# A change to a kernel

A Trainium2 kernel in raw Bass. Each change is traced through the code before it is run; then its result is given, and at the end why.

## The inputs

From the reference program:

~~~python
kernel_name = 'mk_adj_preln_d2_adj_r2_a67b18'
~~~

The reference program's inputs, by name, type and shape:

~~~text
x: float32 [4096, 128]
adj: float32 [4096, 4096]
L0_gnn_embed: float32 [128, 128]
L0_gnn_layer: float32 [256, 128]
L0_gnn_embed_bias: float32 [128]
L0_gnn_layer_bias: float32 [128]
L1_gnn_beta1: float32 [1]
L1_gnn_beta2: float32 [1]
~~~

## The kernel

This version passes the check below. Parts that the changes do not touch are left out, as marked.

~~~python
import numpy as np
import concourse.bass as bass
import concourse.mybir as mybir
from contextlib import ExitStack
def build(nc, x, adj, adj_t, embed, layer, embed_bias, layer_bias, beta1, beta2, out):
    f32, f16, i32 = mybir.dt.float32, mybir.dt.float16, mybir.dt.int32
    ACT, ALU, AX = mybir.ActivationFunctionType, mybir.AluOpType, mybir.AxisListType
    ts, ds = bass.ts, bass.ds
    N, F = x.shape
    P = 128
    NB = N // P
    CH = 512
    CB = CH // P
    NC = N // CH
    TB = 4
    NT = NB // TB
    SB = 2
    NS = NB // SB
    ER = 2
    LAG = 4
    AW = 2 * F + 1
    HB = NB // 2
    EPS, MAX_TANH, LN_EPS, NORM_EPS, LEAK = 1e-7, 1.0 - 1e-6, 1e-5, 1e-12, 0.3
    TINY = 1e-30
    FS = 256.0
    P_LOG = 15 * float(np.log(2.0))
    BETA_MAX = 4.0
    SERIES = 0.25
    ctx = ExitStack()
    with ctx:
        def sb(name, shape, dt=f32):
            return ctx.enter_context(nc.sbuf_tensor(name, shape, dt))
        def sem(name):
            return ctx.enter_context(nc.semaphore(name))
        ring = sb("ring", [P, NT, TB, CH])
        x_sb = sb("x_sb", [P, NB, F])
        h_all = sb("h_all", [P, max(NB * F, LAG * SB * CH)])
        h_sb = h_all[:, 0:NB * F].rearrange("p (b f) -> p b f", f=F)
# ... lines 39 to 41 left out
        v_sb = set1[:, 0:NB * F].rearrange("p (b f) -> p b f", f=F)
        h1_sb = set1[:, NB * F:2 * NB * F].rearrange("p (b f) -> p b f", f=F)
# ... lines 44 to 48 left out
        work = sb("work", [P, (ER + LAG) * SB * CH])
# ... lines 50 to 52 left out
        scr_a = work[:, 0:NB * F].rearrange("p (b f) -> p b f", f=F)
        scr_b = xt0[:, :, :].rearrange("p s n -> p (s n)").bitcast(f32)[:, 0:NB * F].rearrange("p (b f) -> p b f", f=F)
# ... lines 55 to 60 left out
        at_sb = accs[:, :, :].rearrange("p b w -> p (b w)")[:, 0:CH]
        at_sq = accs[:, :, :].rearrange("p b w -> p (b w)")[:, CH:2 * CH]
        w1 = sb("w1", [F, 2 * F])
        w2 = sb("w2", [F, F])
        eb = sb("eb", [P, F])
        lb = sb("lb", [P, F])
        bsq = sb("bsq", [P, F])
        y2 = sb("y2", [P, 2])
        beta = sb("beta", [P, 2])
        beta_abs = sb("beta_abs", [P, 2])
        beta_big = sb("beta_big", [P, 2], i32)
        beta_scale = sb("beta_scale", [P, 2])
        beta_bias = sb("beta_bias", [P, 2])
        beta_sign = sb("beta_sign", [P, 2])
        beta_nsign = sb("beta_nsign", [P, 2])
        p_log = sb("p_log", [P, 1])
        ident = sb("ident", [P, P])
        ones = sb("ones", [P, P])
        ones_h = sb("ones_h", [P, P], f16)
        small = sb("small", [P, 16, HB])
        hh = sb("hh", [P, NB])
        zero = sb("zero", [P, CB])
        neg_t = sb("neg_t", [NB, P])
        neg_rows = sb("neg_rows", [NB, CB, P])
        stats = sb("stats", [P, CB, 6])
        mean_var = sb("mean_var", [P, CB, 2])
        ext = sb("ext", [P, NB])
        ext8 = sb("ext8", [P, NC])
        s_ps = ctx.enter_context(nc.psum_tensor("s_ps", [P, 2, SB * CH], f32))
        acc_ps = ctx.enter_context(nc.psum_tensor("acc_ps", [P, CB, 512], f32))
        g_ps = s_ps[:, 0, 0:CH].rearrange("p (b f) -> p b f", f=F)
        h1_ps = s_ps[:, 0, CH:2 * CH].rearrange("p (b f) -> p b f", f=F)
        w_ps = s_ps[:, 0, 0:CH].rearrange("p (b f) -> p b f", f=F)
        xt_ps = s_ps[:, 1, 0:CH]
        ht_ps = acc_ps[:, 3, :]
        n_ps = acc_ps[:, 2, 0:CB]
        x_in = [sem(f"x_in{i}") for i in range(2)]
        weights_in = sem("weights_in")
        consts_made = sem("consts_made")
        tile_in = [sem(f"tile_in{k}") for k in range(NT)]
        agg_tiles = sem("agg_tiles")
        vec = sem("vec")
        asked = sem("asked")
        told = sem("told")
        flags = sem("flags")
        mean_made = sem("mean_made")
        h_ready = sem("h_ready")
        ht_done = sem("ht_done")
        ht_copied = sem("ht_copied")
        gh_done = sem("gh_done")
        g_copied = sem("g_copied")
        h1_copied = sem("h1_copied")
        v_ready = sem("v_ready")
        at_ready = sem("at_ready")
        w_done = sem("w_done")
        w_read = sem("w_read")
        xn_ready = [sem(f"xn_ready{i}") for i in range(2)]
        xt_done = [sem(f"xt_done{i}") for i in range(2)]
        xt_hi = [sem(f"xt_hi{i}") for i in range(2)]
        xt_lo = [sem(f"xt_lo{i}") for i in range(2)]
# ... lines 121 to 141 left out
        x_v = x.rearrange("(b p) f -> p b f", p=P)
        out_v = out.rearrange("(b p) f -> p b f", p=P)
        adj_v = adj.rearrange("(b p) j -> b p j", p=P)
        def wait(eng, s, value):
            if not isinstance(value, int) or value > 0:
                eng.wait_ge(s, value)
        class Chain:
            def __init__(self, eng, s):
                self.eng, self.s, self.base, self.n = eng, s, 0, 0
            def __call__(self, ins):
                ins.then_inc(self.s, 1)
                self.n += 1
                self.eng.wait_ge(self.s, self.base + self.n)
        def over_f(ap):
            return ap.unsqueeze(2).to_broadcast([P, ap.shape[1], F])
        def over_b(ap, b):
            return ap.unsqueeze(1).to_broadcast([P, b, F])
        ASKS_CHUNK = 6
        ASKS_ROWS = (3, 1)
        block = ctx.enter_context(nc.Block())
        @block.sync
        def _(sp):
            for i in range(2):
                sp.dma_start(x_sb[:, ts(i, HB), :], x_v[:, ts(i, HB), :]).then_inc(x_in[i], 16)
            def load(k, c):
                sp.dma_start(ring[:, k, :, :], adj_tiles[k, :, :, ds(c * CH, CH)]).then_inc(tile_in[k], 16)
            for k in range(NT):
                load(k, 0)
            with sp.Fori(1, NC) as c:
                for k in range(NT):
                    sp.wait_ge(agg_tiles, (c - 1) * NT + (k + 1))
                    load(k, c)
            for la in range(2):
                for k in range(NT):
                    if la == 0:
                        sp.wait_ge(agg_tiles, (NC - 1) * NT + (k + 1))
                    else:
                        sp.wait_ge(mask_done[0], (NC - 1) * NS + 2 * k + 2)
                    load(k, 0)
                with sp.Fori(1, NC) as c:
                    for k in range(NT):
                        sp.wait_ge(mask_done[la], (c - 1) * NS + (2 * k + 2))
                        load(k, c)
        @block.gpsimd
        def _(pool):
            pool.memset(ident[:, :], 0.0).then_inc(consts_made, 1)
            pool.memset(ones[:, :], 1.0).then_inc(consts_made, 1)
            pool.memset(ones_h[:, :], 1.0).then_inc(consts_made, 1)
            pool.memset(src[0][:, :, 2 * F:AW], FS).then_inc(consts_made, 1)
            pool.memset(p_log[:, :], P_LOG).then_inc(consts_made, 1)
            pool.wait_ge(consts_made, 5)
            pool.affine_select(out=ident[:, :], in_=ident[:, :], compare_op=ALU.not_equal, fill=1.0,
                               base=0, pattern=[[-1, P]], channel_multiplier=1).then_inc(consts_made, 1)
            pool.wait_ge(xn_ready[0], NC)
            pool.wait_ge(agg_tiles, NC * NT)
            pool.memset(src[1][:, :, 2 * F:AW], FS).then_inc(consts_made, 1)
            pool.wait_ge(flags, 1)
            for la in range(2):
                with pool.If(pool.value_load(beta_big[0:1, la:la + 1]) != 0):
                    if la == 0:
                        pool.wait_ge(xt_lo[0], NC)
                    else:
                        pool.wait_ge(pl_done[0], NC * NS)
                        pool.wait_ge(ph_done[0], NC * NS)
                    pool.dma_start(adj_rows, adj_v[0, :, :]).then_inc(rows_in[la], 16)
                    with pool.Fori(1, NB) as b:
                        pool.wait_ge(rows_used[la], b)
                        pool.dma_start(adj_rows, adj_v[ds(b, 1), :, :].rearrange("o p j -> p (o j)"))\
                            .then_inc(rows_in[la], 16)
            with pool.Fori(0, NC) as c:
                pool.wait_ge(out_ready, c + 1)
                pool.dma_start(out_v[:, ds(c * CB, CB), :], x_sb[:, ds(c * CB, CB), :]).then_inc(stored, 16)
            pool.wait_ge(stored, 16 * NC)
        @block.tensor
        def _(pe):
            pe.wait_ge(consts_made, 6)
            pe.wait_ge(weights_in, 16 * 7)
            for r in range(NC):
                pe.wait_ge(h_ready, 1 + r // (NC // 2))
                wait(pe, ht_copied, r)
                for b in range(CB):
                    last = nc.tensor.transpose(ht_ps[:, ts(b, P)], h_sb[:, r * CB + b, :], ident[:, :])
                last.then_inc(ht_done, 1)
                pe.wait_ge(ht_copied, r + 1)
                wait(pe, g_copied, r)
                wait(pe, h1_copied, r)
                for b in range(CB):
                    nc.tensor.matmul(g_ps[:, b, :], at_sb[:, ts(b, P)], w1[:, 0:F], start=True, stop=True)
                    last = nc.tensor.matmul(h1_ps[:, b, :], at_sb[:, ts(b, P)], w1[:, F:2 * F],
                                            start=True, stop=True)
                last.then_inc(gh_done, 1)
            def layer_product():
                for b in range(CB):
                    nc.tensor.matmul(w_ps[:, b, :], at_sb[:, ts(b, P)], w2[:, :], start=True, stop=True)
                for b in range(CB):
                    last = nc.tensor.matmul(n_ps[:, b:b + 1], at_sq[:, ts(b, P)], ones[:, 0:1],
                                            start=True, stop=True)
                last.then_inc(w_done, 1)
            def transposes(la, out_ps):
                for b in range(CB):
                    last = nc.tensor.transpose(out_ps[:, ts(b, P)], t3[:, b, :], ident[:, :])
                last.then_inc(xt_done[la], 1)
            def aggregate(c, parity, prev, prev2):
                agg = acc_ps[:, parity, :]
                for k in range(NT):
                    pe.wait_ge(tile_in[k], 16 * c + 16)
                    if prev2 and k == 0:
                        pe.wait_ge(at_ready, c - 1)
                    for b in range(TB):
                        jb = k * TB + b
                        if not prev and jb % HB == 0:
                            pe.wait_ge(v_ready, 1 + jb // HB)
                        last = nc.tensor.matmul(agg, v_sb[:, jb, :], ring[:, k, b, :],
                                                start=jb == 0, stop=jb == NB - 1)
                    last.then_inc(agg_tiles, 1)
                    if prev and k == 0:
                        pe.wait_ge(at_ready, c)
                        wait(pe, w_read, c - 1)
                        layer_product()
                    if prev2 and k == 3:
                        pe.wait_ge(xn_ready[0], c - 1)
                        transposes(0, xt_ps)
            aggregate(0, 0, False, False)
            aggregate(1, 1, True, False)
# ... lines 266 to 275 left out
            HI, LO = 0, 1
            PAIRS = ((HI, HI), (HI, LO), (LO, HI))
            def scores(la, c, t, shifted):
                slot_free = clamped[la] if shifted else exp_done[la]
                wait(pe, slot_free, c * NS + (t - 1))
                if shifted and t == 0:
                    pe.wait_ge(shift_ready[la], c + 1)
                for u in range(SB):
# ... lines 284 to 287 left out
                    if shifted:
                        last = nc.tensor.matmul(o, ones[0:NB, :], neg_rows[:, :, :].rearrange("b c p -> b (c p)"),
                                                start=False, stop=True)
                last.then_inc(s_done[la], 1)
            def weighted_sum(la, c, t):
                pe.wait_ge(pl_done[la], c * NS + (t + 1))
                if t == 0:
                    wait(pe, acc_out[la], c)
                for u in range(SB):
                    jb = t * SB + u
                    for b in range(CB):
# ... lines 299 to 301 left out
                        last = nc.tensor.matmul(acc_ps[:, b, F:AW], pl_ring[:, t % LAG, col],
                                                src[la][:, jb, F:AW], start=False, stop=jb == NB - 1)
                last.then_inc(pv_done[la], 1)
            def row_maxima(la):
                def block_row(b):
                    for j in range(NC):
                        wait(pe, sm_read[la], b * NC + j)
                        for n, (p, q) in enumerate(PAIRS):
                            last = nc.tensor.matmul(s_ps[:, 0, 0:CH], xt[la][:, p, ds(b * P, P)],
                                                    xt[la][:, q, ts(j, CH)], start=n == 0, stop=n == 2)
                        last.then_inc(sm_done[la], 1)
                block_row(0)
                with pe.Fori(1, NB) as b:
                    block_row(b)
                pe.wait_ge(neg_ready[la], 1)
                nc.tensor.transpose(s_ps[0:NB, 1, 0:P], ext[:, :], ident[:, :]).then_inc(neg_done[la], 1)
                pe.wait_ge(neg_ready[la], 2)
            def chunk(la, c, first, shifted):
                for t in range(NS):
# ... lines 321 to 325 left out
                    if first and t == LAG - 1:
                        for jb in range(NB):
                            last = nc.tensor.matmul(acc_ps[:, 0, 0:AW], ones_h[:, :], src[la][:, jb, :],
                                                    start=jb == 0, stop=jb == NB - 1)
                        last.then_inc(sums_done[la], 1)
                        pe.wait_ge(sums_out[la], 1)
                if la == 0 and not first:
                    pe.wait_ge(clamped[la] if shifted else exp_done[la], c * NS + (NS - 1))
                    pe.wait_ge(xn_ready[1], c)
                    transposes(1, s_ps[:, 0, 0:CH])
# ... lines 336 to 338 left out
            def attention(la, shifted):
                if shifted:
                    row_maxima(la)
                chunk(la, 0, True, shifted)
                with pe.Fori(1, NC) as c:
                    chunk(la, c, False, shifted)
                for t in range(1, LAG):
                    weighted_sum(la, NC - 1, NS - LAG + t)
                if la == 0:
                    pe.wait_ge(xn_ready[1], NC)
                    transposes(1, s_ps[:, 0, 0:CH])
# ... lines 350 to 358 left out
        def _(act):
            for dst, s in ((w1[:, 0:F], embed), (w1[:, F:2 * F], layer[0:F, :]), (w2[:, :], layer[F:2 * F, :]),
# ... lines 361 to 363 left out
                           (beta[:, 1:2], beta2.rearrange("(a f) -> a f", a=1).to_broadcast([P, 1]))):
                act.dma_start(dst, s).then_inc(weights_in, 16)
            asks = [0, 0]
            def on(func, dst, s, **kw):
                asks[1] += 1
                act.wait_ge(asked, asks[0] + asks[1])
                nc.scalar.activation(dst, s, func, **kw).then_inc(told, 1)
            def log_terms(z, plus, minus):
                on(ACT.Ln, plus, z, bias=1.0)
                on(ACT.Ln, minus, z, bias=1.0, scale=-1.0)
            def sm(i, w):
                return small[:, i, 0:w]
            for i in range(2):
                on(ACT.Square, scr_b[:, ts(i, HB), :], scr_a[:, ts(i, HB), :])
            for i in range(2):
                on(ACT.Square, scr_b[:, ts(i, HB), :], h_sb[:, ts(i, HB), :])
            for r in range(NC):
                act.wait_ge(ht_done, r + 1)
                wait(act, gh_done, r)
                nc.scalar.activation(at_sb, ht_ps, ACT.Copy).then_inc(ht_copied, 1)
                act.wait_ge(gh_done, r + 1)
                nc.scalar.activation(h1_sb[:, ts(r, CB), :], h1_ps, ACT.Copy).then_inc(h1_copied, 1)
            for i in range(2):
                log_terms(sm(4, HB), sm(5, HB), sm(6, HB))
                on(ACT.Square, scr_b[:, ts(i, HB), :], scr_a[:, ts(i, HB), :])
                on(ACT.Tanh, sm(5, HB), sm(4, HB))
                on(ACT.Square, scr_b[:, ts(i, HB), :], scr_a[:, ts(i, HB), :])
                log_terms(sm(4, HB), sm(5, HB), sm(6, HB))
            start = asks[1]
            def split_columns(la, c, ps):
                act.wait_ge(xt_done[la], c + 1)
                nc.scalar.activation(xt[la][:, 0, ds(c * CH, CH)], ps, ACT.Copy).then_inc(xt_hi[la], 1)
            def gnn_chunk(c, parity, first):
                act.wait_ge(agg_tiles, c * NT + NT)
                if first:
                    act.wait_ge(gh_done, NC)
                else:
                    act.wait_ge(w_done, c)
                nc.scalar.activation(at_sq, acc_ps[:, parity, :], ACT.Square)
                nc.scalar.activation(at_sb, acc_ps[:, parity, :], ACT.Copy).then_inc(at_ready, 1)
                on(ACT.Tanh, sm(5, CB), sm(4, CB))
                log_terms(sm(4, CB), sm(5, CB), sm(6, CB))
# ... lines 406 to 410 left out
            def turn(c, parity, first):
                asks[0], asks[1] = c * ASKS_CHUNK + start, 0
                gnn_chunk(c, parity, first)
                assert asks[1] == ASKS_CHUNK
# ... lines 415 to 421 left out
            def exps(la, c, t, shifted):
                if shifted:
                    act.wait_ge(clamped[la], c * NS + (t + 1))
                    nc.scalar.activation(e_ring[:, t % ER, :], e_ring[:, t % ER, :], ACT.Exp,
                                         bias=p_log[:, 0:1]).then_inc(exp_done[la], 1)
                    return
                act.wait_ge(s_done[la], c * NS + (t + 1))
                wait(act, mask_done[la], c * NS + (t + 1 - ER))
                nc.scalar.activation(e_ring[:, t % ER, :], s_ps[:, t % 2, :], ACT.Exp,
                                     bias=beta_bias[:, la:la + 1], scale=beta_scale[:, la:la + 1])\
                    .then_inc(exp_done[la], 1)
            def p_hi(la, c, t):
                act.wait_ge(mask_done[la], c * NS + (t + 1))
                wait(act, pv_done[la], c * NS + (t + 1 - LAG))
                nc.scalar.activation(ph_ring[:, t % LAG, :], m_ring[:, t % LAG, :], ACT.Copy)\
                    .then_inc(ph_done[la], 1)
            def sums_leave(la, c):
                act.wait_ge(pv_done[la], c * NS + NS)
                nc.scalar.activation(accs[:, :, :], acc_ps[:, :, 0:AW], ACT.Copy).then_inc(acc_out[la], 1)
            def ask_of(la, c, n):
                act.wait_ge(asked, c * ASKS_ROWS[la] + (asks_la[la] + n + 1))
            def averages(la, c):
                ask_of(la, c, 0)
                for b in range(CB):
                    last = nc.scalar.activation(t1[:, b, :], t2[:, b, :], ACT.Copy, scale=small[:, 0, b:b + 1])
                last.then_inc(told, 1)
            def squares(c):
                ask_of(0, c, 1)
                for b in range(CB):
                    last = nc.scalar.activation(t2[:, b, :], t1[:, b, :], ACT.Square,
                                                accum_out=small[:, 2, b:b + 1])
                last.then_inc(told, 1)
            def rows_hi(c):
                nc.scalar.activation(src[1][:, ds(c * CB, CB), F:2 * F], t1[:, :, :], ACT.Copy, scale=FS)\
                    .then_inc(told, 1)
            def normalised(c):
                ask_of(0, c, 2)
                for b in range(CB):
                    last = nc.scalar.activation(t3[:, b, :], t1[:, b, :], ACT.Copy, scale=small[:, 1, b:b + 1])
                last.then_inc(xn_ready[1], 1)
            def chunk(la, c, first, shifted):
                for t in range(NS):
# ... lines 464 to 474 left out
                    if first and t == LAG - 1:
                        act.wait_ge(sums_done[la], 1)
                        nc.scalar.activation(fallback[:, :], acc_ps[:, 0, 0:AW], ACT.Copy).then_inc(sums_out[la], 1)
                    if not first and t == LAG:
                        averages(la, c - 1)
# ... lines 480 to 483 left out
            def attention(la, shifted):
                chunk(la, 0, True, shifted)
                with act.Fori(1, NC) as c:
                    chunk(la, c, False, shifted)
                p_hi(la, NC - 1, NS - 1)
                sums_leave(la, NC - 1)
                averages(la, NC - 1)
                if la == 0:
                    squares(NC - 1)
                    rows_hi(NC - 1)
                    normalised(NC - 1)
                    split_columns(1, NC - 1, s_ps[:, 0, 0:CH])
            asks_la = [asks_gnn, asks_gnn + NC * ASKS_ROWS[0]]
            act.wait_ge(flags, 1)
            for la in range(2):
                with act.If(act.value_load(beta_big[0:1, la:la + 1]) == 0):
# ... lines 500 to 503 left out
        def _(dve):
            step = Chain(dve, vec)
            answers, asks = [0, 0], [0]
            V = nc.vector
            def ask(ins, n=1):
                ins.then_inc(asked, n)
                asks[0] += n
                dve.wait_ge(asked, answers[0] + asks[0])
            def answered(n=1):
                answers[1] += n
                dve.wait_ge(told, answers[0] + answers[1])
            def sm(i, w):
                return small[:, i, 0:w]
            def total(dst, s):
                step(V.tensor_reduce(dst, s, axis=AX.X, op=ALU.add))
            def inv_sqrt(y, v, t):
                step(V.tensor_scalar(y.bitcast(i32), v.bitcast(i32), 1, None, ALU.logical_shift_right))
                step(V.tensor_scalar(y.bitcast(i32), y.bitcast(i32), -1.0, float(0x5F3759DF), ALU.mult, ALU.add))
                for _ in range(3):
                    step(V.tensor_tensor(t, y, y, ALU.mult))
                    step(V.scalar_tensor_tensor(t, t, -0.5, v, ALU.mult, ALU.mult))
                    step(V.scalar_tensor_tensor(y, t, 1.5, y, ALU.add, ALU.mult))
            def norm(n, rn, squares, eps, w):
                v, t = sm(14, w), sm(15, w)
                step(V.tensor_scalar(v, squares, TINY, None, ALU.max))
                inv_sqrt(rn, v, t)
                V.tensor_tensor(n, rn, v, ALU.mult)
                step(V.tensor_scalar(rn, rn, 1.0 / eps, None, ALU.min))
                step(V.tensor_scalar(n, n, eps, None, ALU.max))
            def atanh_over(c, n, rn, w):
                z, lp, lm, u, s = (sm(i, w) for i in (4, 5, 6, 7, 8))
                ask(V.tensor_scalar(z, n, MAX_TANH, None, ALU.min), 2)
                step(V.tensor_tensor(u, z, z, ALU.mult))
                step(V.tensor_scalar(s, u, 1.0 / 13, None, ALU.mult))
                for k in (11, 9, 7, 5, 3):
                    step(V.scalar_tensor_tensor(s, s, 1.0 / k, u, ALU.add, ALU.mult))
                step(V.scalar_tensor_tensor(s, s, 1.0, z, ALU.add, ALU.mult))
                answered(2)
                step(V.tensor_tensor(lp, lp, lm, ALU.subtract))
                step(V.scalar_tensor_tensor(s, lp, -0.5, s, ALU.mult, ALU.add))
                step(V.tensor_scalar(u, z, SERIES, None, ALU.is_lt))
                step(V.tensor_tensor(s, s, u, ALU.mult))
                step(V.scalar_tensor_tensor(s, lp, 0.5, s, ALU.mult, ALU.add))
                step(V.tensor_tensor(c, s, rn, ALU.mult))
            def product_scalars(nw, c, gb, ww, y, w):
                z, th, al, xy, x2 = (sm(i, w) for i in (4, 5, 11, 12, 13))
                step(V.tensor_tensor(z, nw, c, ALU.mult))
                ask(V.tensor_scalar(z, z, EPS, None, ALU.max))
                step(V.reciprocal(al, z))
                step(V.tensor_tensor(al, al, c, ALU.mult))
                answered()
                step(V.tensor_tensor(al, al, th, ALU.mult))
                V.tensor_tensor(xy, al, gb, ALU.mult)
                step(V.tensor_tensor(x2, al, al, ALU.mult))
                V.tensor_scalar(xy, xy, 2.0, 1.0, ALU.mult, ALU.add)
                step(V.tensor_tensor(x2, x2, ww, ALU.mult))
                step(V.scalar_tensor_tensor(gb, x2, y, xy, ALU.mult, ALU.add))
                step(V.tensor_scalar(gb, gb, EPS, None, ALU.max))
                V.scalar_tensor_tensor(xy, xy, y, al, ALU.add, ALU.mult)
                step(V.reciprocal(gb, gb))
                V.tensor_scalar(x2, x2, -1.0, 1.0, ALU.mult, ALU.add)
                step(V.tensor_tensor(xy, xy, gb, ALU.mult))
                step(V.tensor_tensor(x2, x2, gb, ALU.mult))
            def gnn_product(dst, w_in, scr, c, bias, y, w):
                gb, ww, xy, x2 = (sm(i, w) for i in (9, 10, 12, 13))
                answered()
                total(ww, scr)
                step(V.tensor_tensor(scr, w_in, over_b(bias, w), ALU.mult))
                total(gb, scr)
                norm(sm(4, w), sm(5, w), ww, TINY, w)
                step(V.tensor_copy(sm(11, w), sm(4, w)))
                product_scalars(sm(11, w), c, gb, ww, y, w)
                step(V.tensor_tensor(scr, over_b(bias, w), over_f(x2), ALU.mult))
                step(V.tensor_tensor(dst, w_in, over_f(xy), ALU.mult))
                step(V.tensor_tensor(dst, dst, scr, ALU.add))
            dve.wait_ge(weights_in, 16 * 7)
            for i, b in enumerate((eb, lb)):
                step(V.tensor_tensor(bsq[:, :], b[:, :], b[:, :], ALU.mult))
                total(y2[:, i:i + 1], bsq[:, :])
            step(V.tensor_scalar(beta_nsign[:, :], beta[:, :], -1.0, None, ALU.mult))
            step(V.tensor_tensor(beta_abs[:, :], beta[:, :], beta_nsign[:, :], ALU.max))
            step(V.tensor_scalar(beta_scale[:, :], beta[:, :], 1.0 / FS ** 2, None, ALU.mult))
            step(V.tensor_scalar(beta_bias[:, :], beta_abs[:, :], -1.0, P_LOG, ALU.mult, ALU.add))
            step(V.tensor_scalar(beta_sign[:, :], beta[:, :], 0.0, None, ALU.is_ge))
            step(V.tensor_scalar(beta_sign[:, :], beta_sign[:, :], 2.0, -1.0, ALU.mult, ALU.add))
            step(V.tensor_scalar(beta_nsign[:, :], beta_sign[:, :], -1.0, None, ALU.mult))
            V.tensor_scalar(beta_big[:, :], beta_abs[:, :], BETA_MAX, None, ALU.is_gt).then_inc(flags, 1)
            half = [ts(i, HB) for i in range(2)]
            for i in range(2):
                dve.wait_ge(x_in[i], 16)
                total(sm(i, HB), x_sb[:, half[i], :])
                step(V.tensor_scalar(sm(i, HB), sm(i, HB), 1.0 / F, None, ALU.mult))
                ask(V.tensor_tensor(scr_a[:, half[i], :], x_sb[:, half[i], :], over_f(sm(i, HB)), ALU.subtract))
            for i in range(2):
                answered()
                total(sm(i, HB), scr_b[:, half[i], :])
                step(V.tensor_scalar(sm(i, HB), sm(i, HB), 1.0 / F, LN_EPS, ALU.mult, ALU.add))
                inv_sqrt(sm(2, HB), sm(i, HB), sm(3, HB))
                ask(V.scalar_tensor_tensor(h_sb[:, half[i], :], scr_a[:, half[i], :], 0.0, over_f(sm(2, HB)),
                                           ALU.max, ALU.mult))
                V.tensor_copy(sm(3, HB), sm(2, HB)).then_inc(h_ready, 1)
            for i in range(2):
                answered()
                total(hh[:, half[i]], scr_b[:, half[i], :])
            for r in range(NC):
                dve.wait_ge(gh_done, r + 1)
                V.tensor_copy(scr_a[:, ts(r, CB), :], g_ps).then_inc(g_copied, 1)
            dve.wait_ge(g_copied, NC)
            for i in range(2):
                g = scr_a[:, half[i], :]
                norm(sm(0, HB), sm(1, HB), hh[:, half[i]], EPS, HB)
                atanh_over(sm(2, HB), sm(0, HB), sm(1, HB), HB)
                ask(V.tensor_copy(sm(3, HB), sm(2, HB)))
                gnn_product(g, g, scr_b[:, half[i], :], sm(3, HB), eb[:, :], y2[:, 0:1], HB)
                ask(V.tensor_copy(sm(3, HB), sm(2, HB)))
                answered()
                total(sm(3, HB), scr_b[:, half[i], :])
                norm(sm(0, HB), sm(1, HB), sm(3, HB), EPS, HB)
                atanh_over(sm(2, HB), sm(0, HB), sm(1, HB), HB)
                V.tensor_tensor(v_sb[:, half[i], :], g, over_f(sm(2, HB)), ALU.mult).then_inc(v_ready, 1)
            assert asks[0] == answers[1]
            start = answers[1]
            steps_start = step.n
            def split_columns(la, c, ps):
                dve.wait_ge(xt_hi[la], c + 1)
                V.tensor_tensor(xt[la][:, 1, ds(c * CH, CH)], ps, xt[la][:, 0, ds(c * CH, CH)], ALU.subtract)\
                    .then_inc(xt_lo[la], 1)
            def gnn_chunk(c, first):
                rows = ds(c * CB, CB)
                both, squares = slice(CB, 2 * CB), small[:, 2, 0:2 * CB]
                dve.wait_ge(w_done, c + 1)
                norm(sm(4, CB), sm(1, CB), n_ps, EPS, CB)
# ... lines 636 to 651 left out
                step(ins)
                V.tensor_copy(sm(10, CB), small[:, 2, both]).then_inc(w_read, 1)
                dve.wait_ge(w_read, c + 1)
                step(V.tensor_tensor(small[:, 2, 0:CB], sm(7, CB), hh[:, rows], ALU.add))
# ... lines 656 to 663 left out
                for b in range(CB):
                    ins = V.scalar_tensor_tensor(t1[:, b, :], t1[:, b, :], small[:, 12, b:b + 1], t2[:, b, :],
                                                 ALU.mult, ALU.add)
                step(ins)
                ask(V.tensor_tensor(t1[:, :, :], x_sb[:, rows, :], t1[:, :, :], ALU.add))
                for b in range(CB):
                    ins = V.bn_stats(stats[:, b, :], t1[:, b, :])
                step(ins)
                V.memset(sm(0, CB), 0.0)
                for b in range(CB):
                    ins = V.bn_aggr(mean_var[:, b, :], stats[:, b, :])
                step(ins)
                V.tensor_scalar(small[:, 2, 0:CB], mean_var[:, :, 1], LN_EPS, None, ALU.add)
                for b in range(CB):
                    ins = V.tensor_scalar(t2[:, b, :], t1[:, b, :], mean_var[:, b, 0:1], None, ALU.subtract)
                step(ins)
                for b in range(CB):
                    ins = V.scalar_tensor_tensor(t3[:, b, :], t2[:, b, :], 0.0, t2[:, b, :], ALU.max, ALU.mult,
                                                 accum_out=small[:, 2, CB + b:CB + b + 1])
                step(ins)
                step(V.tensor_scalar(squares, squares, TINY, None, ALU.max))
                inv_sqrt(sm(1, 2 * CB), squares, sm(3, 2 * CB))
                for b in range(CB):
                    ins = V.tensor_scalar(t2[:, b, :], t2[:, b, :], 0.0, small[:, 1, b:b + 1], ALU.max, ALU.mult)
                ask(ins)
# ... lines 689 to 698 left out
            STEPS = 80
            def gnn_turn(c, first):
                step.base, step.n = c * STEPS + steps_start, 0
                answers[0], answers[1], asks[0] = c * ASKS_CHUNK + start, 0, 0
                gnn_chunk(c, first)
                assert step.n == STEPS and answers[1] == ASKS_CHUNK, (step.n, answers[1])
# ... lines 705 to 711 left out
            def clamp(la, c, t):
                dve.wait_ge(s_done[la], c * NS + (t + 1))
                wait(dve, mask_done[la], c * NS + (t + 1 - ER))
                V.tensor_scalar(e_ring[:, t % ER, :], s_ps[:, t % 2, :], beta_scale[:, la:la + 1], 0.0,
                                ALU.mult, ALU.min).then_inc(clamped[la], 1)
            def mask(la, c, t):
                k, half_tile = t * SB // TB, t * SB % TB
                dve.wait_ge(exp_done[la], c * NS + (t + 1))
                if half_tile == 0:
                    dve.wait_ge(tile_in[k], 16 * c + (tile_base[la] + 16))
                wait(dve, pl_done[la], c * NS + (t + 1 - LAG))
                V.scalar_tensor_tensor(m_ring[:, t % LAG, :], ring[:, k, half_tile:half_tile + SB, :]
                                       .rearrange("p b i -> p (b i)"), 0.0, e_ring[:, t % ER, :],
                                       ALU.is_gt, ALU.mult).then_inc(mask_done[la], 1)
            def p_lo(la, c, t):
                dve.wait_ge(ph_done[la], c * NS + (t + 1))
                wait(dve, pv_done[la], c * NS + (t + 1 - LAG))
                V.tensor_tensor(pl_ring[:, t % LAG, :], m_ring[:, t % LAG, :], ph_ring[:, t % LAG, :],
                                ALU.subtract).then_inc(pl_done[la], 1)
            def averages(la, c):
                step.base, step.n = c * ROWS[la] + steps_la[la], 0
                den = accs[:, :, 2 * F]
                dve.wait_ge(acc_out[la], c + 1)
                V.tensor_scalar(zero[:, :], den, 0.0, None, ALU.is_equal)
                step(V.tensor_scalar(sm(1, CB), den, TINY, None, ALU.max))
                step(V.reciprocal(sm(0, CB), sm(1, CB)))
                V.tensor_tensor(t2[:, :, :], accs[:, :, 0:F], accs[:, :, F:2 * F], ALU.add).then_inc(asked, 1)
            def leaky(la, c):
                dve.wait_ge(told, c * TOLD_ROWS[la] + (told_la[la] + 1))
# ... lines 741 to 747 left out
                else:
                    step(ins)
                    rows = ds(c * CB, CB)
                    V.tensor_tensor(x_sb[:, rows, :], x_sb[:, rows, :], t1[:, :, :], ALU.add).then_inc(out_ready, 1)
            def rows_lo(c):
                rows = ds(c * CB, CB)
                dve.wait_ge(told, c * TOLD_ROWS[0] + (told_la[0] + 3))
                V.scalar_tensor_tensor(src[1][:, rows, 0:F], t1[:, :, :], FS, src[1][:, rows, F:2 * F],
                                       ALU.mult, ALU.subtract)
            NORM_PARTS = 13
# ... lines 758 to 781 left out
            ROWS = (3 + NORM_PARTS - 1, 4)
            TOLD_ROWS = (3, 1)
# ... lines 784 to 819 left out
            def shift_rows(la, c):
                wait(dve, s_done[la], c * NS)
                V.tensor_tensor(neg_rows[:, :, :], neg_t[:, :].unsqueeze(1).to_broadcast([NB, CB, P]),
                                ident[0:NB, ds(c * CB, CB)].unsqueeze(2).to_broadcast([NB, CB, P]),
                                ALU.mult).then_inc(shift_ready[la], 1)
# ... lines 825 to 867 left out
def kernel(x, adj, L0_gnn_embed, L0_gnn_layer, L0_gnn_embed_bias, L0_gnn_layer_bias, L1_gnn_beta1, L1_gnn_beta2):
    import concourse.bacc as bacc
    from concourse.bass_utils import run_bass_kernel_spmd
    arrays = {"x": x, "adj": adj, "adj_t": np.asarray(adj).T, "embed": L0_gnn_embed, "layer": L0_gnn_layer,
              "embed_bias": L0_gnn_embed_bias, "layer_bias": L0_gnn_layer_bias,
              "beta1": L1_gnn_beta1, "beta2": L1_gnn_beta2}
    arrays = {f"in_{k}": np.ascontiguousarray(a) for k, a in arrays.items()}
    nc = bacc.Bacc("TRN2", target_bir_lowering=False, num_devices=1)
    args = [nc.dram_tensor(k, a.shape, mybir.dt.float32, kind="ExternalInput").ap() for k, a in arrays.items()]
    out = nc.dram_tensor("out_0", arrays["in_x"].shape, mybir.dt.float32, kind="ExternalOutput").ap()
    build(nc, *args, out)
    return run_bass_kernel_spmd(nc, [arrays], core_ids=[0]).results[0]["out_0"]
~~~

## The check

Each version is built for the chip and then run in the instruction-level simulator with its race detector on. The run must end, and the outputs must be finite and agree with the reference within bounds. A version can fail by a data race, a semaphore race, a deadlock, NaN or inf, wrong values, a read of memory that it has not written, or a refusal by the build. The simulator fills memory that was never written with NaN and refuses most reads of bytes that still belong to an earlier tile.

## Change 1, to the kernel above

~~~diff
--- before.py
+++ after.py
@@ -19,7 +19,7 @@
     ER = 2
     LAG = 4
     AW = 2 * F + 1
-    HB = NB // 2
+    XP = 4
     EPS, MAX_TANH, LN_EPS, NORM_EPS, LEAK = 1e-7, 1.0 - 1e-6, 1e-5, 1e-12, 0.3
     TINY = 1e-30
     FS = 256.0
@@ -76,25 +76,26 @@
         p_log = sb("p_log", [P, 1])
         ident = sb("ident", [P, P])
         ones = sb("ones", [P, P])
+        ht_sb = [at_sb, at_sq]
         ones_h = sb("ones_h", [P, P], f16)
-        small = sb("small", [P, 16, HB])
+        small = sb("small", [P, 16, NB])
         hh = sb("hh", [P, NB])
         zero = sb("zero", [P, CB])
         neg_t = sb("neg_t", [NB, P])
         neg_rows = sb("neg_rows", [NB, CB, P])
-        stats = sb("stats", [P, CB, 6])
-        mean_var = sb("mean_var", [P, CB, 2])
+        stats = sb("stats", [P, NB, 6])
+        mean_var = sb("mean_var", [P, NB, 2])
         ext = sb("ext", [P, NB])
         ext8 = sb("ext8", [P, NC])
         s_ps = ctx.enter_context(nc.psum_tensor("s_ps", [P, 2, SB * CH], f32))
         acc_ps = ctx.enter_context(nc.psum_tensor("acc_ps", [P, CB, 512], f32))
-        g_ps = s_ps[:, 0, 0:CH].rearrange("p (b f) -> p b f", f=F)
-        h1_ps = s_ps[:, 0, CH:2 * CH].rearrange("p (b f) -> p b f", f=F)
+        g_ps = [s_ps[:, i, 0:CH].rearrange("p (b f) -> p b f", f=F) for i in range(2)]
+        h1_ps = [s_ps[:, i, CH:2 * CH].rearrange("p (b f) -> p b f", f=F) for i in range(2)]
         w_ps = s_ps[:, 0, 0:CH].rearrange("p (b f) -> p b f", f=F)
         xt_ps = s_ps[:, 1, 0:CH]
-        ht_ps = acc_ps[:, 3, :]
+        ht_ps = [acc_ps[:, 2 + i, :] for i in range(2)]
         n_ps = acc_ps[:, 2, 0:CB]
-        x_in = [sem(f"x_in{i}") for i in range(2)]
+        x_in = [sem(f"x_in{i}") for i in range(XP)]
         weights_in = sem("weights_in")
         consts_made = sem("consts_made")
         tile_in = [sem(f"tile_in{k}") for k in range(NT)]
@@ -104,7 +105,10 @@
         told = sem("told")
         flags = sem("flags")
         mean_made = sem("mean_made")
+        xs_ready = sem("xs_ready")
         h_ready = sem("h_ready")
+        r_ready = sem("r_ready")
+        rr_done = sem("rr_done")
         ht_done = sem("ht_done")
         ht_copied = sem("ht_copied")
         gh_done = sem("gh_done")
@@ -161,8 +165,8 @@
         block = ctx.enter_context(nc.Block())
         @block.sync
         def _(sp):
-            for i in range(2):
-                sp.dma_start(x_sb[:, ts(i, HB), :], x_v[:, ts(i, HB), :]).then_inc(x_in[i], 16)
+            for i in range(XP):
+                sp.dma_start(x_sb[:, ts(i, NB // XP), :], x_v[:, ts(i, NB // XP), :]).then_inc(x_in[i], 16)
             def load(k, c):
                 sp.dma_start(ring[:, k, :, :], adj_tiles[k, :, :, ds(c * CH, CH)]).then_inc(tile_in[k], 16)
             for k in range(NT):
@@ -216,19 +220,22 @@
         def _(pe):
             pe.wait_ge(consts_made, 6)
             pe.wait_ge(weights_in, 16 * 7)
+            def h_transposes(r):
+                pe.wait_ge(h_ready, r + 1)
+                wait(pe, ht_copied, r - 1)
+                for b in range(CB):
+                    last = nc.tensor.transpose(ht_ps[r % 2][:, ts(b, P)], h_sb[:, r * CB + b, :], ident[:, :])
+                last.then_inc(ht_done, 1)
+            h_transposes(0)
             for r in range(NC):
-                pe.wait_ge(h_ready, 1 + r // (NC // 2))
-                wait(pe, ht_copied, r)
-                for b in range(CB):
-                    last = nc.tensor.transpose(ht_ps[:, ts(b, P)], h_sb[:, r * CB + b, :], ident[:, :])
-                last.then_inc(ht_done, 1)
+                if r + 1 < NC:
+                    h_transposes(r + 1)
                 pe.wait_ge(ht_copied, r + 1)
-                wait(pe, g_copied, r)
-                wait(pe, h1_copied, r)
-                for b in range(CB):
-                    nc.tensor.matmul(g_ps[:, b, :], at_sb[:, ts(b, P)], w1[:, 0:F], start=True, stop=True)
-                    last = nc.tensor.matmul(h1_ps[:, b, :], at_sb[:, ts(b, P)], w1[:, F:2 * F],
-                                            start=True, stop=True)
+                wait(pe, g_copied, r - 1)
+                for b in range(CB):
+                    for ps, w in ((h1_ps, w1[:, F:2 * F]), (g_ps, w1[:, 0:F])):
+                        last = nc.tensor.matmul(ps[r % 2][:, b, :], ht_sb[r % 2][:, ts(b, P)], w,
+                                                start=True, stop=True)
                 last.then_inc(gh_done, 1)
             def layer_product():
                 for b in range(CB):
@@ -249,8 +256,8 @@
                         pe.wait_ge(at_ready, c - 1)
                     for b in range(TB):
                         jb = k * TB + b
-                        if not prev and jb % HB == 0:
-                            pe.wait_ge(v_ready, 1 + jb // HB)
+                        if not prev and b == 0:
+                            pe.wait_ge(v_ready, k + 1)
                         last = nc.tensor.matmul(agg, v_sb[:, jb, :], ring[:, k, b, :],
                                                 start=jb == 0, stop=jb == NB - 1)
                     last.then_inc(agg_tiles, 1)
@@ -373,22 +380,31 @@
                 on(ACT.Ln, minus, z, bias=1.0, scale=-1.0)
             def sm(i, w):
                 return small[:, i, 0:w]
-            for i in range(2):
-                on(ACT.Square, scr_b[:, ts(i, HB), :], scr_a[:, ts(i, HB), :])
-            for i in range(2):
-                on(ACT.Square, scr_b[:, ts(i, HB), :], h_sb[:, ts(i, HB), :])
+            def relu(r):
+                act.wait_ge(xs_ready, r + 1)
+                nc.scalar.activation(h_sb[:, ts(r, CB), :], scr_b[:, ts(r, CB), :], ACT.Relu).then_inc(h_ready, 1)
+            relu(0)
             for r in range(NC):
+                if r + 1 < NC:
+                    relu(r + 1)
                 act.wait_ge(ht_done, r + 1)
-                wait(act, gh_done, r)
-                nc.scalar.activation(at_sb, ht_ps, ACT.Copy).then_inc(ht_copied, 1)
-                act.wait_ge(gh_done, r + 1)
-                nc.scalar.activation(h1_sb[:, ts(r, CB), :], h1_ps, ACT.Copy).then_inc(h1_copied, 1)
-            for i in range(2):
-                log_terms(sm(4, HB), sm(5, HB), sm(6, HB))
-                on(ACT.Square, scr_b[:, ts(i, HB), :], scr_a[:, ts(i, HB), :])
-                on(ACT.Tanh, sm(5, HB), sm(4, HB))
-                on(ACT.Square, scr_b[:, ts(i, HB), :], scr_a[:, ts(i, HB), :])
-                log_terms(sm(4, HB), sm(5, HB), sm(6, HB))
+                wait(act, gh_done, r - 1)
+                nc.scalar.activation(ht_sb[r % 2], ht_ps[r % 2], ACT.Copy).then_inc(ht_copied, 1)
+                if r == NC - 2:
+                    log_terms(sm(4, NB), sm(5, NB), sm(6, NB))
+                for q in ((r - 1,) if 0 < r < NC - 1 else (r - 1, r) if r else ()):
+                    act.wait_ge(gh_done, q + 1)
+                    nc.scalar.activation(h1_sb[:, ts(q, CB), :], h1_ps[q % 2], ACT.Copy).then_inc(h1_copied, 1)
+                    nc.scalar.activation(scr_a[:, ts(q, CB), :], g_ps[q % 2], ACT.Copy).then_inc(g_copied, 1)
+            on(ACT.Tanh, sm(5, NB), sm(4, NB))
+            for r in range(NC):
+                act.wait_ge(r_ready, r + 1)
+                for b in range(CB):
+                    q = r * CB + b
+                    last = nc.scalar.activation(scr_b[:, q, :], scr_a[:, q, :], ACT.Square,
+                                                accum_out=small[:, 3, q:q + 1])
+            last.then_inc(rr_done, 1)
+            log_terms(sm(4, NB), sm(5, NB), sm(6, NB))
             start = asks[1]
             def split_columns(la, c, ps):
                 act.wait_ge(xt_done[la], c + 1)
@@ -564,18 +580,6 @@
                 V.tensor_scalar(x2, x2, -1.0, 1.0, ALU.mult, ALU.add)
                 step(V.tensor_tensor(xy, xy, gb, ALU.mult))
                 step(V.tensor_tensor(x2, x2, gb, ALU.mult))
-            def gnn_product(dst, w_in, scr, c, bias, y, w):
-                gb, ww, xy, x2 = (sm(i, w) for i in (9, 10, 12, 13))
-                answered()
-                total(ww, scr)
-                step(V.tensor_tensor(scr, w_in, over_b(bias, w), ALU.mult))
-                total(gb, scr)
-                norm(sm(4, w), sm(5, w), ww, TINY, w)
-                step(V.tensor_copy(sm(11, w), sm(4, w)))
-                product_scalars(sm(11, w), c, gb, ww, y, w)
-                step(V.tensor_tensor(scr, over_b(bias, w), over_f(x2), ALU.mult))
-                step(V.tensor_tensor(dst, w_in, over_f(xy), ALU.mult))
-                step(V.tensor_tensor(dst, dst, scr, ALU.add))
             dve.wait_ge(weights_in, 16 * 7)
             for i, b in enumerate((eb, lb)):
                 step(V.tensor_tensor(bsq[:, :], b[:, :], b[:, :], ALU.mult))
@@ -588,39 +592,56 @@
             step(V.tensor_scalar(beta_sign[:, :], beta_sign[:, :], 2.0, -1.0, ALU.mult, ALU.add))
             step(V.tensor_scalar(beta_nsign[:, :], beta_sign[:, :], -1.0, None, ALU.mult))
             V.tensor_scalar(beta_big[:, :], beta_abs[:, :], BETA_MAX, None, ALU.is_gt).then_inc(flags, 1)
-            half = [ts(i, HB) for i in range(2)]
-            for i in range(2):
+            def blocks(r):
+                return range(r * CB, (r + 1) * CB)
+            for i in range(XP):
                 dve.wait_ge(x_in[i], 16)
-                total(sm(i, HB), x_sb[:, half[i], :])
-                step(V.tensor_scalar(sm(i, HB), sm(i, HB), 1.0 / F, None, ALU.mult))
-                ask(V.tensor_tensor(scr_a[:, half[i], :], x_sb[:, half[i], :], over_f(sm(i, HB)), ALU.subtract))
-            for i in range(2):
-                answered()
-                total(sm(i, HB), scr_b[:, half[i], :])
-                step(V.tensor_scalar(sm(i, HB), sm(i, HB), 1.0 / F, LN_EPS, ALU.mult, ALU.add))
-                inv_sqrt(sm(2, HB), sm(i, HB), sm(3, HB))
-                ask(V.scalar_tensor_tensor(h_sb[:, half[i], :], scr_a[:, half[i], :], 0.0, over_f(sm(2, HB)),
-                                           ALU.max, ALU.mult))
-                V.tensor_copy(sm(3, HB), sm(2, HB)).then_inc(h_ready, 1)
-            for i in range(2):
-                answered()
-                total(hh[:, half[i]], scr_b[:, half[i], :])
+                for b in range(i * NB // XP, (i + 1) * NB // XP):
+                    ins = V.bn_stats(stats[:, b, :], x_sb[:, b, :])
+                step(ins)
+                V.memset(sm(0, NB), 0.0)
+                for b in range(i * NB // XP, (i + 1) * NB // XP):
+                    ins = V.bn_aggr(mean_var[:, b, :], stats[:, b, :])
+            step(ins)
+            step(V.tensor_scalar(sm(0, NB), mean_var[:, :, 1], LN_EPS, None, ALU.add))
+            inv_sqrt(sm(1, NB), sm(0, NB), sm(2, NB))
             for r in range(NC):
-                dve.wait_ge(gh_done, r + 1)
-                V.tensor_copy(scr_a[:, ts(r, CB), :], g_ps).then_inc(g_copied, 1)
-            dve.wait_ge(g_copied, NC)
-            for i in range(2):
-                g = scr_a[:, half[i], :]
-                norm(sm(0, HB), sm(1, HB), hh[:, half[i]], EPS, HB)
-                atanh_over(sm(2, HB), sm(0, HB), sm(1, HB), HB)
-                ask(V.tensor_copy(sm(3, HB), sm(2, HB)))
-                gnn_product(g, g, scr_b[:, half[i], :], sm(3, HB), eb[:, :], y2[:, 0:1], HB)
-                ask(V.tensor_copy(sm(3, HB), sm(2, HB)))
-                answered()
-                total(sm(3, HB), scr_b[:, half[i], :])
-                norm(sm(0, HB), sm(1, HB), sm(3, HB), EPS, HB)
-                atanh_over(sm(2, HB), sm(0, HB), sm(1, HB), HB)
-                V.tensor_tensor(v_sb[:, half[i], :], g, over_f(sm(2, HB)), ALU.mult).then_inc(v_ready, 1)
+                for b in blocks(r):
+                    ins = V.tensor_scalar(scr_b[:, b, :], x_sb[:, b, :], mean_var[:, b, 0:1], small[:, 1, b:b + 1],
+                                          ALU.subtract, ALU.mult)
+                ins.then_inc(xs_ready, 1)
+            dve.wait_ge(xs_ready, NC)
+            for b in range(NB):
+                ins = V.scalar_tensor_tensor(scr_a[:, b, :], scr_b[:, b, :], 0.0, scr_b[:, b, :],
+                                             ALU.max, ALU.mult, accum_out=hh[:, b:b + 1])
+            step(ins)
+            norm(sm(0, NB), sm(1, NB), hh[:, :], EPS, NB)
+            atanh_over(sm(2, NB), sm(0, NB), sm(1, NB), NB)
+            for r in range(NC):
+                dve.wait_ge(g_copied, r + 1)
+                for b in blocks(r):
+                    V.scalar_tensor_tensor(scr_b[:, b, :], scr_a[:, b, :], 1.0, scr_a[:, b, :],
+                                           ALU.mult, ALU.mult, accum_out=small[:, 10, b:b + 1])
+                    ins = V.scalar_tensor_tensor(h_sb[:, b, :], scr_a[:, b, :], 1.0, eb[:, :],
+                                                 ALU.mult, ALU.mult, accum_out=small[:, 9, b:b + 1])
+            step(ins)
+            norm(sm(0, NB), sm(1, NB), sm(10, NB), EPS, NB)
+            product_scalars(sm(0, NB), sm(2, NB), sm(9, NB), sm(10, NB), y2[:, 0:1], NB)
+            for r in range(NC):
+                for b in blocks(r):
+                    ins = V.tensor_scalar(scr_b[:, b, :], eb[:, :], small[:, 13, b:b + 1], None, ALU.mult)
+                step(ins)
+                for b in blocks(r):
+                    ins = V.scalar_tensor_tensor(scr_a[:, b, :], scr_a[:, b, :], small[:, 12, b:b + 1],
+                                                 scr_b[:, b, :], ALU.mult, ALU.add)
+                ins.then_inc(r_ready, 1)
+            dve.wait_ge(rr_done, 1)
+            norm(sm(0, NB), sm(1, NB), sm(3, NB), EPS, NB)
+            atanh_over(sm(2, NB), sm(0, NB), sm(1, NB), NB)
+            for r in range(NC):
+                for b in blocks(r):
+                    ins = V.tensor_scalar(v_sb[:, b, :], scr_a[:, b, :], small[:, 2, b:b + 1], None, ALU.mult)
+                ins.then_inc(v_ready, 1)
             assert asks[0] == answers[1]
             start = answers[1]
             steps_start = step.n
@@ -673,7 +694,7 @@
                 for b in range(CB):
                     ins = V.bn_aggr(mean_var[:, b, :], stats[:, b, :])
                 step(ins)
-                V.tensor_scalar(small[:, 2, 0:CB], mean_var[:, :, 1], LN_EPS, None, ALU.add)
+                V.tensor_scalar(small[:, 2, 0:CB], mean_var[:, 0:CB, 1], LN_EPS, None, ALU.add)
                 for b in range(CB):
                     ins = V.tensor_scalar(t2[:, b, :], t1[:, b, :], mean_var[:, b, 0:1], None, ALU.subtract)
                 step(ins)
~~~

### Trace

1. Hunks in order.
   - `HB` goes and `XP = 4` comes.
   - `ht_sb = [at_sb, at_sq]`. `small`, `stats` and `mean_var` grow to NB.
   - `g_ps`, `h1_ps` and `ht_ps` become pairs. `x_in` has four semaphores, and `xs_ready`, `r_ready` and `rr_done` are new.
   - sync: x arrives in four loads.
   - PE: `h_transposes(r)` runs one ahead, and the matmuls alternate buffers. `aggregate` waits `v_ready, k + 1`.
   - ACT: `relu(r)` is new. ACT copies `g_ps` into `scr_a`, with log_terms at `r == NC - 2`, one Tanh, squares into `small[:, 3]`, then log_terms.
   - DVE: `gnn_product` goes. The prologue is rewritten with bn_stats, xs in `scr_b`, norms through a write to `scr_a`, products, and v per chunk. `gnn_chunk` reads `mean_var[:, 0:CB, 1]`.

2. Sizes. `g_ps` views CH = 512 columns as (b f) and is indexed by CB = 4 blocks, so F = 128. In the passing code `small[:, 2, 0:2 * CB]` needs HB >= 8, so NB >= 16 and NC >= 4. NC = 4, NB = 16, NT = 4 is used below; a larger NC only lengthens the middle.

3. PSUM. `s_ps` spans 4 banks and `acc_ps` 4 banks. g[0] and h1[0] lie in banks 0 and 1, g[1] and h1[1] in banks 2 and 3, ht in banks 6 and 7.
   - Can PE write a bank still being read? Matmuls for r=2 reuse banks 0 and 1 after `wait(pe, g_copied, 1)`. The h1 copy of q=0 stands before the g copy on ACT, and the Trainium skill (PSUM page) calls ScalarE's queue strict FIFO, so `g_copied` = 1 follows the h1 read too.
   - Transposes r=2 into bank 6 wait `ht_copied` 1. ACT's overwrite of `ht_sb[0]` at r=2 waits `gh_done` 1. These close.
   - Matmuls are all start=True and stop=True, so nothing accumulates across groups.

4. Ask counts. The first `atanh_over` raises `asked` to 2, `product_scalars` to 3, and the second atanh to 5. ACT waits 1 and 2 in log_terms at r=2, 3 for Tanh, 4 and 5 at the end. `told` reaches 5 and `answers[1]` is 5, so the assert holds.

5. Can the log_terms inside the ACT loop hang? At r=2 ACT waits for `asked`. DVE reaches that ask after `xs_ready` NC, the hh pass and norm, none of which waits on ACT. PE needs `ht_copied` 3, incremented before log_terms. At r=3 ACT copies q=2 and then q=3. For q=2, PE needs `g_copied` 1, given at r=1. For q=3, PE needs `g_copied` 2, given at r=2. No cycle.

6. `h_sb` and `scr_b`. `relu(r)` reads `scr_b` after `xs_ready` r+1. DVE overwrites `scr_b` and `h_sb` of chunk r only after `g_copied` r+1, which follows `gh_done` r+1, `ht_copied` r+1, `ht_done` r+1 and `h_ready` r+1. Both the relu read and the transpose read are covered.

7. `scr_a` now has two writers early on. DVE: `V.scalar_tensor_tensor(scr_a[:, b, :], scr_b[:, b, :], 0.0, ...accum_out=hh[:, b:b + 1])` for all 16 blocks, after `dve.wait_ge(xs_ready, NC)`. ACT: `nc.scalar.activation(scr_a[:, ts(q, CB), :], g_ps[q % 2], ACT.Copy)`. What puts ACT's write after DVE's throwaway product?
   - ACT trips: relu(0) waits `xs_ready` 1. At r=0, relu(1) waits 2, then `ht_done` 1 and the ht copy, with q empty.
   - At r=1, relu(2) waits `xs_ready` 3, then `ht_done` 2 and the ht copy. `r == NC - 2` is false (1 against 2). Then q=0: `gh_done` 1, the h1 copy, and the g copy into `scr_a` blocks 0..3.
   - What ACT has learnt of DVE by then is `xs_ready` >= 3. `gh_done` 1 depends on `ht_copied` 1, `h_ready` up to 2, `weights_in` and `consts_made`. None follows the hh pass.
   - DVE's writes of blocks 0..3 come after `xs_ready` 4. No wait links the two in either direction; the DVE wait on `g_copied` stands after the whole pass.

8. Does the log_terms wait rescue it? `asked` >= 1 does follow the pass, because `step(ins)` and norm stand before the ask. It is met only in trip r=2, ahead of q=1. So q=1, 2, 3 are ordered, while q=0 was copied one trip earlier. With NC = 8, q=0 to q=4 would be exposed.

9. What would an overlap do? If DVE's product lands later it replaces g in blocks 0..3. The likely timing may place DVE first, since PE's transposes and fp32 matmuls intervene, so values may still come out right. The accesses are nonetheless unordered writes of the same bytes by two engines.

10. Later accesses.
    - The DVE square pass reads `scr_a` chunk r after `g_copied` r+1.
    - After `r_ready` r+1, ACT reads `scr_a` and writes `scr_b` chunk r. DVE's read of that `scr_b` chunk is by the incrementing instruction and those before it on an in-order queue.
    - `rr_done` covers `small[:, 3]` before norm. Slot 3 is not written by DVE in between (slots 4 to 8 and 11 to 15 are used).
    - `v_ready` k+1 covers four blocks of tile k.

11. bn path. Each group's `bn_stats` has a `step` before its `bn_aggr`; the last `bn_aggr` has one before `mean_var` is read. The `memset` of `sm(0, NB)` is overwritten by a later instruction of the same engine. `mean_var[:, 0:CB, 1]` matches the 4-wide destination in `gnn_chunk`, whose remaining lines are partly left out.

12. Weighing. Shapes, counts and PSUM reuse hold. Step 7 leaves the first g copy on ACT and the hh product on DVE writing `scr_a` blocks 0..3 with no ordering, whatever the schedule. The forecast is a data race reported on that buffer, ahead of any wrong value it might cause.

Verdict before the run: it fails with a data race (chance of passing: 10 in 100).

### Result

The version failed with a data race.

~~~text
RaceCondition: Single-core race (core 0)
WRITE(work) without proper synchronization with prior op WRITE(work) which is Activation instruction #14, but this WRITE is only synchronized with Activation instructions through #0.
Prior Instruction I-4629 : ACT Activation out=[dt.float32@work_set:[[6144, 128], [1, 512]]] in=[dt.float32@s_ps_set:[[2048, 128], [1, 512]], 0, 1, 0] func=ActivationFunctionType.Copy  update:S[g_copied]++1
Current Instruction I-6139 : DVE TensorScalarPtr wait:S[xs_ready]>=8 out=[dt.float32@work_set:[[6144, 128], [1, 128]], dt.float32@hh_set:[[32, 128], [1, 1]]] in=[dt.float32@xt0_set:[[4096, 128], [1, 128]], 0, dt.float32@xt0_set:[[4096, 128], [1, 128]]] op0=AluOpType.max reverse0=False op1=AluOpType.mult reverse1=False apply_transpose=False is_tensor_scalar_addr=False is_scalar_tensor_tensor=True is_tensor_tensor_scan=False negate_second_output=False 
~~~

## Trying a fix

Step 7 found this: the message pairs ACT's copy into `work` (I-4629, `g_copied`) with DVE's throwaway product (I-6139), which waits only `xs_ready` >= 8. The product needs separate bytes; `v_sb` is unread until `v_ready`, and using it adds no wait to ACT's early copies.

~~~diff
--- before.py
+++ after.py
@@ -613,5 +613,5 @@
             dve.wait_ge(xs_ready, NC)
             for b in range(NB):
-                ins = V.scalar_tensor_tensor(scr_a[:, b, :], scr_b[:, b, :], 0.0, scr_b[:, b, :],
+                ins = V.scalar_tensor_tensor(v_sb[:, b, :], scr_b[:, b, :], 0.0, scr_b[:, b, :],
                                              ALU.max, ALU.mult, accum_out=hh[:, b:b + 1])
             step(ins)
~~~

DVE no longer touches `scr_a` before `g_copied`, so ACT's copies are its first writes. The real `v_sb` values come later from DVE, and PE reads them only after `v_ready`. No count or space changes. The risk is an early alias of `set1` in left-out lines, or a later fault hidden by this one; the printed orderings otherwise close, so passing is likely. Chance of passing: 85 in 100.

The patched version passed the check.

The pass confirms that moving the product's main output to `v_sb` cures the fault, with no wait added and the change otherwise whole; the patched version was not run on a chip. A wait in ACT before its q = 0 copy, on a count raised after DVE's pass, would also do, but would order the early copies behind that pass. The lines that define `set1` are left out, so that `v_sb` shares no bytes with anything in use at that point rests on the pass, not on the printed code.

## Why change 1 failed

The deciding rule, that engines are ordered only by semaphores, is in the Trainium skill (architecture page). Before the change DVE itself copied `g_ps` into `scr_a`, so that buffer had one writing engine in the prologue. A chip could lose g in the exposed blocks if DVE's product landed second; not run.

The trace in hindsight. The forecast was right, and by the right cause. Step 7 decided it: it followed both writers of `scr_a` and looked for a wait between them.

Step 8's count for NC = 8, q = 0 to 4 exposed, recounts correctly: log_terms stands in trip r = 6, ahead of the q = 5 copy. The run's `xs_ready` count shows that NC was 8; step 2 used 4 as a stated minimum.

Step 9's timing remark is a guess that the result does not settle for a chip; in this run the message goes against it, with ACT's copy as the prior instruction and DVE's product as the current one. The patched version's pass, with only the product's destination changed, supports the closings in steps 3 to 6 and 10 within the simulator. Step 11 noted that part of `gnn_chunk` is left out. Step 10's list of the slots of `small` that DVE uses is incomplete: the new prologue also writes slots 0, 1, 2, 9 and 10. Its conclusion about slot 3 holds, since DVE writes no slot of `small` between the first `r_ready` and the wait on `rr_done`.

To carry over. When an accumulating instruction needs only its `accum_out`, treat its main output as a real write: for each access to the same bytes by another engine, look for a wait or a chain of waits that orders the two. Look again when a change moves such an access to a different engine.
